# A change to a kernel

A Trainium2 kernel in raw Bass. Each change is traced through the code before it is run; then its result is given, and at the end why.

## The kernel

This version passes the check below. Parts that the changes do not touch are left out, as marked.

~~~python
from contextlib import ExitStack
import concourse.bass as bass
from concourse import mybir
F32 = mybir.dt.float32
F32R = mybir.dt.float32r
BF16 = mybir.dt.bfloat16
I32 = mybir.dt.int32
ALU = mybir.AluOpType
ACT = mybir.ActivationFunctionType
P = 128
EPS = 1e-5
MASKED = 2.0 ** 127
LAYERS = 2
FACTORS = ("WqT", "WkT", "WvT", "Wo")
# ... lines 15 to 22 stand in the diff
def item_order(graphs):
    order = [(0, b) for b in range(5)] + [(1, 0), (1, 1)]
    for b in range(5, graphs - 1):
        order += [(0, b), (1, b - 3)]
    return order[:-1] + [(0, graphs - 1)] + [(1, b) for b in range(graphs - 5, graphs)]
def gnn_two_layers(nc, x, x_t, adj, weights, out):
    B, L, D = x.shape
    LC, DC = L // P, D // P
    assert (LC, DC) == (2, 2)
# ... lines 32 to 44 stand in the diff
    UNTURNED = [k for k, (layer, b) in enumerate(ORDER) if layer == 1 and b not in TURNED]
    SCALE = -1.0 / float(D) ** 0.5
    ROOT_D = float(D) ** 0.5
    def item(k, turn):
# ... lines 49 to 55 stand in the diff
    def wait_items(eng, sem, it, lag=0):
# ... lines 57 to 62 stand in the diff
        with eng.Fori(0, TURNS) as turn:
            for k in range(FIRST, FIRST + BODY):
                slot(k, turn)
        for k in range(FIRST + BODY * TURNS, ITEMS + DRAIN):
            slot(k, 0)
    with ExitStack() as ctx:
        def sb(name, shape, dt=F32):
            return ctx.enter_context(nc.sbuf_tensor(name, shape, dt))
        def bank(name):
            return ctx.enter_context(nc.psum_tensor(name, [P, 2, 256], F32))
        def sem(name):
            return ctx.enter_context(nc.semaphore(name))
        ident = sb("ident", [P, P])
        minus_half = sb("minus_half", [P, LC])
        d_eps = sb("d_eps", [P, LC])
        a_hi = [sb(f"a_hi{l}", [P, DC, D], F32R) for l in range(LAYERS)]
        a_lo = [sb(f"a_lo{l}", [P, DC, D], F32R) for l in range(LAYERS)]
        hc_hi = [[sb(f"hc_hi{l}{i}", [P, DC, 2, L], F32R) for i in range(2)] for l in range(LAYERS)]
        hc_lo = [[sb(f"hc_lo{l}{i}", [P, DC, 2, L], F32R) for i in range(2)] for l in range(LAYERS)]
        bo = [sb(f"bo{l}", [P, D]) for l in range(LAYERS)]
        gamma = [sb(f"gamma{l}", [P, D]) for l in range(LAYERS)]
        beta = [sb(f"beta{l}", [P, D]) for l in range(LAYERS)]
        w_in = {(l, w): sb(f"w_{w}{l}", [P, DC, D]) for l in range(LAYERS) for w in FACTORS}
        xt_in = [sb(f"xt_in{i}", [P, DC, L]) for i in range(4)]
        x_in = [sb(f"x_in{i}", [P, LC, D]) for i in range(4)]
        adj_in = [sb(f"adj_in{i}", [P, LC, L], I32) for i in range(4)]
        mask = [sb(f"mask{i}", [P, LC, L], BF16) for i in range(5)]
        x_mid = [sb(f"x_mid{i}", [P, LC, D]) for i in range(4)]
        x_out = sb("x_out", [P, LC, D])
        blocks = [sb(f"blocks{i}", [P, QUADS, P]) for i in range(2)]
        xt_mid = [sb(f"xt_mid{i}", [P, QUADS, P]) for i in range(2)]
        bounce = [nc.dram_tensor(f"bounce{i}", [QUADS, QUAD, QUADS, P], F32, kind="Internal").ap() for i in range(2)]
        bounce_in = [t.rearrange("a i b e -> (a i) b e") for t in bounce]
# ... lines 96 to 104 stand in the diff
        y = [sb(f"y{i}", [P, LC, D]) for i in range(2)]
        centred = [sb(f"centred{i}", [P, LC, D]) for i in range(2)]
        normal = [sb(f"normal{i}", [P, LC, D]) for i in range(2)]
# ... lines 108 to 114 stand in the diff
        var_eps = [sb(f"var_eps{i}", [P, LC]) for i in range(2)]
        rstd = [sb(f"rstd{i}", [P, LC]) for i in range(2)]
        ps_xt, ps_h, ps_pt, ps_o = (bank(n) for n in ("ps_xt", "ps_h", "ps_pt", "ps_o"))
        ps_sv = [ctx.enter_context(nc.psum_tensor(f"ps_sv{i}", [P, LC, 2, L], F32)) for i in range(2)]
        ps_w = [[ps_sv[1][:, 0], ps_sv[1][:, 1]], [ps_xt[:], ps_sv[0][:, 0]]]
        last_out = normal[(ITEMS - 1) % 2]
        qk_loaded = [sem(f"qk_loaded{l}") for l in range(LAYERS)]
        vo_loaded = [sem(f"vo_loaded{l}") for l in range(LAYERS)]
        vec_loaded = [sem(f"vec_loaded{l}") for l in range(LAYERS)]
        xt_loaded = [sem(f"xt_loaded{i}") for i in range(4)]
        x_loaded = [sem(f"x_loaded{i}") for i in range(4)]
        adj_loaded = [sem(f"adj_loaded{i}") for i in range(4)]
        stored = sem("stored")
# ... lines 128 to 133 stand in the diff
        h_psum, pt_psum, o_psum = (sem(n) for n in ("h_psum", "pt_psum", "o_psum"))
        sv_psum = [sem(f"sv_psum{c}") for c in range(LC)]
        s_masked = [sem(f"s_masked{c}") for c in range(LC)]
        xt_hi_done, h_hi_done, v_hi_done, pt_hi_done = (
            sem(n) for n in ("xt_hi_done", "h_hi_done", "v_hi_done", "pt_hi_done"))
        xt_lo_done, h_lo_done, v_lo_done, pt_lo_done = (
            sem(n) for n in ("xt_lo_done", "h_lo_done", "v_lo_done", "pt_lo_done"))
        prob_done, inv_done, y_done, mean_done, square_done = (
            sem(n) for n in ("prob_done", "inv_done", "y_done", "mean_done", "square_done"))
        x_bias_done, centred_done, var_done, rstd_done, normal_done = (
            sem(n) for n in ("x_bias_done", "centred_done", "var_done", "rstd_done", "normal_done"))
        mask_done, xt_psum, mid_done, out_done = (sem(n) for n in ("mask_done", "xt_psum", "mid_done", "out_done"))
        last_done = sem("last_done")
        x_rows = x.rearrange("b (c p) d -> b p c d", p=P)
        xt_rows = x_t.rearrange("b (c p) l -> b p c l", p=P)
        adj_rows = adj.rearrange("b (c p) m -> b p c m", p=P)
        out_rows = out.rearrange("b (c p) d -> b p c d", p=P)
        def by_block(tile):
            return tile[:].rearrange("p f (c a j) -> p c f a j", c=LC, a=QUADS, j=QUAD)
        def of_blocks(tile):
            return tile[:].rearrange("p a (c f j) -> p c f a j", c=LC, f=DC, j=QUAD)
# ... lines 155 to 165 stand in the diff
            def load(dst, src, loaded):
                sp.dma_start(dst[:], src).then_inc(loaded, DMA)
            def load_weight(l, w, loaded):
                load(w_in[l, w], weights[l, w].rearrange("(c p) n -> p c n", p=P), loaded[l])
            def load_xt(b):
                load(xt_in[b], xt_rows[b], xt_loaded[b])
            def load_adj(b):
                load(adj_in[b], adj_rows[b], adj_loaded[b])
            def load_x(b):
                load(x_in[b], x_rows[b], x_loaded[b])
            def load_vectors(l):
                for tile, name in ((bo, "bo"), (gamma, "gamma"), (beta, "beta")):
                    load(tile[l], weights[l, name].partition_broadcast(P), vec_loaded[l])
            load_weight(0, "WqT", qk_loaded)
# ... lines 180 to 184 left out
            load_adj(0)
            load_xt(2)
            load_x(0)
            load_weight(1, "WqT", qk_loaded)
            load_weight(1, "WkT", qk_loaded)
            load_vectors(0)
            load_adj(1)
            load_xt(3)
            load_x(1)
            load_adj(2)
            load_weight(1, "WvT", vo_loaded)
            load_weight(1, "Wo", vo_loaded)
            load_x(2)
            load_adj(3)
# ... lines 199 to 222 stand in the diff
                    sp.wait_ge(last_done, i * LC + c + 1)
                    sp.dma_start(out_rows[b][:, c, :], tile[:, c, :]).then_inc(stored, DMA)
            sp.wait_ge(stored, DMA * (B - 2 + 2 * LC))
        @block.tensor
        def _(pe):
            def transpose4(dst, src):
                for f in range(2):
                    for r in range(2):
                        last = nc.tensor.transpose(dst[:, f, r * P:(r + 1) * P], src[:, r, f * P:(f + 1) * P],
                                                   ident[:])
                return last
            def product(dst, lhs_hi, lhs_lo, rhs_hi, rhs_lo):
                for r in range(2):
                    rows = slice(r * P, (r + 1) * P)
                    terms = [(h, g, f) for f in range(2)
                             for h, g in ((lhs_lo, rhs_hi), (lhs_hi, rhs_lo), (lhs_hi, rhs_hi))]
                    for i, (h, g, f) in enumerate(terms):
                        last = nc.tensor.matmul(dst[:, r, :], h[:, f, rows], g[:, f, :],
                                                start=(i == 0), stop=(i == len(terms) - 1))
                return last
            def combine_weights(l, i):
                lhs, rhs, loaded = ("WkT", "WqT", qk_loaded) if i == 0 else ("WvT", "Wo", vo_loaded)
                pe.wait_ge(loaded[l], 2 * DMA)
                if (l, i) == (1, 0):
                    pe.wait_ge(h_lo_done, 2)
                if (l, i) == (1, 1):
                    pe.wait_ge(v_lo_done, 3)
                for r in range(2):
                    for f in range(2):
                        last = nc.tensor.matmul(ps_w[l][i][:, r, :], w_in[l, lhs][:, f, r * P:(r + 1) * P],
                                                w_in[l, rhs][:, f, :], start=(f == 0), stop=(f == 1))
                last.then_inc(w_psum, 1)
            pe.wait_ge(ident_done, 1)
            for i in range(WARM_UP):
                nc.tensor.matmul(ps_xt[:, 0, 0:P], ident[:], ident[:], start=True, stop=True)
            combine_weights(0, 0)
            combine_weights(0, 1)
            def project(it, k):
                if k == 0 or k == POS[1, 0]:
                    pe.wait_ge(w_lo_done, 1 if k == 0 else 4)
                wait_items(pe, xt_lo_done, it)
                wait_items(pe, h_lo_done, it, lag=2 if k in (1, 2) else 1)
                product(h_bank(k), a_hi[it.layer], a_lo[it.layer], xt_hi[it.n4], xt_lo[it.n4]).then_inc(h_psum, 1)
            def scores_and_values(it, k):
# ... lines 267 to 271 left out
                    pe.wait_ge(w_lo_done, 6)
                wait_items(pe, h_lo_done, it)
                wait_items(pe, v_lo_done, it, lag=2)
                xh, xl, hh, hl = xt_hi[it.n4], xt_lo[it.n4], hc_hi[it.layer][it.n2], hc_lo[it.layer][it.n2]
                for c in range(LC):
                    rows = slice(c * P, (c + 1) * P)
                    terms = [(u, w, f) for f in range(DC) for u, w in ((xl, hh), (xh, hl), (xh, hh))]
                    for i, (u, w, f) in enumerate(terms):
                        last = nc.tensor.matmul(ps_sv[it.n2][:, c, :, :], u[:, f, rows], w[:, f, :, :],
                                                start=(i == 0), stop=(i == len(terms) - 1))
                    last.then_inc(sv_psum[c], 1)
            def slot(k, turn):
                it, before, after, later = (item(k + d, turn) for d in (0, -1, 1, 2))
                if after is not None:
# ... lines 286 to 292 stand in the diff
                    combine_weights(1, 1)
                if later is not None and later.layer == 1 and not later.turned:
                    if k + 2 == POS[1, 0]:
                        pe.wait_ge(w_lo_done, 4)
                    if k + 2 == UNTURNED[TURNED.start]:
                        pe.wait_ge(centred_done, IN_PLACE.stop)
                        pe.wait_ge(square_done, IN_PLACE.stop)
                    pe.wait_ge(mid_done, later.b + 1)
# ... lines 301 to 315 stand in the diff
        def _(act):
            def split_a(l):
                act.wait_ge(w_psum, 2 * l + 1)
                nc.scalar.activation(a_hi[l][:], ps_w[l][0], ACT.Copy, scale=SCALE).then_inc(w_hi_done, 1)
            def split_c(l):
                act.wait_ge(w_psum, 2 * l + 2)
                nc.scalar.activation(hc_hi[l][0][:, :, 1, :], ps_w[l][1], ACT.Copy).then_inc(w_hi_done, 1)
            def copy_c(l):
                act.wait_ge(w_hi_done, 3 * l + 2)
                nc.scalar.activation(hc_hi[l][1][:, :, 1, :], hc_hi[l][0][:, :, 1, :].bitcast(F32),
                                     ACT.Copy).then_inc(w_hi_done, 1)
            def high_half(it, psum_ready, dst, src, done):
                wait_items(act, psum_ready, it)
                nc.scalar.activation(dst, src, ACT.Copy).then_inc(done, 1)
            def high_half_of_x(it):
                wait_items(act, sv_psum[1], it, lag=4)
                if it.layer == 1 and it.turned:
                    act.wait_ge(turned_loaded[it.b2], it.due)
                    nc.scalar.activation(by_block(xt_hi[it.n4]), of_blocks(xt_mid[it.b2]),
                                         ACT.Copy).then_inc(xt_hi_done, 1)
                    return
                if it.layer == 1:
                    act.wait_ge(xt_psum, it.b + 1 if it.b < TURNED.start else it.b + 1 - len(TURNED))
                    src = ps_xt
                else:
# ... lines 341 to 364 stand in the diff
                if k == 2:
                    split_a(1)
                if k == 3:
                    split_c(1)
                    copy_c(1)
# ... lines 370 to 390 stand in the diff
            split_a(0)
            split_c(0)
            high_half_of_h(item(0, 0), 0)
            run_slots(act, slot)
        @block.vector
        def _(dve):
            nc.vector.memset(minus_half[:], -0.5).then_inc(consts_done, 1)
            nc.vector.memset(d_eps[:], D * EPS).then_inc(consts_done, 1)
            def split_a(l):
                dve.wait_ge(w_hi_done, 3 * l + 1)
                nc.vector.scalar_tensor_tensor(a_lo[l][:], ps_w[l][0], SCALE, a_hi[l][:].bitcast(F32),
                                               ALU.mult, ALU.subtract).then_inc(w_lo_done, 1)
            def split_c(l):
                dve.wait_ge(w_hi_done, 3 * l + 2)
                nc.vector.tensor_tensor(hc_lo[l][0][:, :, 1, :], ps_w[l][1],
                                        hc_hi[l][0][:, :, 1, :].bitcast(F32), ALU.subtract).then_inc(w_lo_done, 1)
            def copy_c(l):
                dve.wait_ge(w_lo_done, 3 * l + 2)
                dve.wait_ge(w_hi_done, 3 * l + 3)
                nc.vector.tensor_copy(hc_lo[l][1][:, :, 1, :],
                                      hc_lo[l][0][:, :, 1, :].bitcast(F32)).then_inc(w_lo_done, 1)
            def low_half(it, hi_done, dst, src, hi, done):
                wait_items(dve, hi_done, it)
                nc.vector.tensor_tensor(dst, src, hi.bitcast(F32), ALU.subtract).then_inc(done, 1)
            def low_half_of_h(it, k):
# ... lines 416 to 447 stand in the diff
                    nc.vector.tensor_tensor_reduce(out=ps_sv[it.n2][:, c, 0, :], in0=ps_sv[it.n2][:, c, 0, :],
                                                   in1=mask[it.mask][:, c, :], scale=1.0, scalar=3.0e38,
# ... lines 450 to 471 stand in the diff
                    low_half_of_h(after, k + 1)
# ... lines 473 to 481 stand in the diff
                if later is not None and later.layer == 1 and not later.turned:
# ... lines 483 to 490 stand in the diff
                if k == 2:
                    split_a(1)
                if k == 3:
# ... lines 494 to 505 stand in the diff
            def make_mask(it):
                dve.wait_ge(adj_loaded[it.b4], it.round * DMA + DMA)
                nc.vector.tensor_scalar(mask[it.mask][:], adj_in[it.b4][:], 0.0, MASKED, ALU.is_equal,
                                        ALU.mult).then_inc(mask_done, 1)
            split_a(0)
            split_c(0)
            low_half_of_h(item(0, 0), 0)
            make_mask(item(0, 0))
            run_slots(dve, slot)
        @block.gpsimd
        def _(pool):
            nc.gpsimd.memset(ident[:], 0.0).then_inc(ident_zero, 1)
            pool.wait_ge(ident_zero, 1)
            nc.gpsimd.affine_select(out=ident[:], in_=ident[:], compare_op=ALU.not_equal, fill=1.0, base=0,
                                    pattern=[[-1, P]], channel_multiplier=1).then_inc(ident_done, 1)
            def scale_gamma(l):
                pool.wait_ge(vec_loaded[l], 3 * DMA)
                nc.gpsimd.tensor_scalar(gamma[l][:], gamma[l][:], ROOT_D, 0.0, ALU.mult,
                                        ALU.add).then_inc(gamma_done, 1)
            def per_row(tile):
                return tile[:].unsqueeze(1).to_broadcast([P, LC, D])
            def low_half_of_x(it):
                wait_items(pool, xt_hi_done, it)
                if it.layer == 1:
                    nc.gpsimd.tensor_tensor(by_block(xt_lo[it.n4]), of_blocks(xt_mid[it.b2]),
                                            by_block(xt_hi[it.n4]).bitcast(F32), ALU.subtract).then_inc(xt_lo_done, 1)
                    return
                nc.gpsimd.tensor_tensor(xt_lo[it.n4][:], xt_in[it.b4][:], xt_hi[it.n4][:].bitcast(F32),
                                        ALU.subtract).then_inc(xt_lo_done, 1)
            low_half_of_x(item(0, 0))
            low_half_of_x(item(1, 0))
# ... lines 537 to 586 stand in the diff
            run_slots(pool, slot)
_VECTORS = ("bo", "gamma", "beta")
def kernel(**inputs):
    import numpy as _np
    import concourse.bacc as _bacc
    from concourse import mybir as _mybir
    from concourse.bass_utils import run_bass_kernel_spmd as _run
    nc = _bacc.Bacc("TRN2", target_bir_lowering=False, num_devices=1)
    arrays = {}
    def dram_in(name, a):
        a = _np.ascontiguousarray(a)
        arrays[f"in_{name}_dram"] = a
        return nc.dram_tensor(f"in_{name}_dram", a.shape, _mybir.dt.from_np(a.dtype), kind="ExternalInput").ap()
    x, adj = dram_in("x", inputs["x"]), dram_in("adj", inputs["adj"])
    x_t = dram_in("x_t", _np.transpose(inputs["x"], (0, 2, 1)))
    weights = {}
    for l in range(LAYERS):
        for w in FACTORS:
            a = inputs[f"L{l}_gnn_{w[:2]}"]
            weights[l, w] = dram_in(f"L{l}_{w}", _np.transpose(a) if w.endswith("T") else a)
        for w in _VECTORS:
            weights[l, w] = dram_in(f"L{l}_{w}", inputs[f"L{l}_gnn_{w}"])
    out = nc.dram_tensor("out_dram", inputs["x"].shape, _mybir.dt.float32, kind="ExternalOutput").ap()
# ... lines 610 to 612 left out
~~~

## The check

Each version is built for the chip and then run in the instruction-level simulator with its race detector on. The run must end, and the outputs must be finite and agree with the reference within bounds. A version can fail by a data race, a semaphore race, a deadlock, NaN or inf, wrong values, a read of memory that it has not written, or a refusal by the build. The simulator fills memory that was never written with NaN and refuses most reads of bytes that still belong to an earlier tile.

## Change 1, to the kernel above

~~~diff
--- before.py
+++ after.py
@@ -15,8 +15,9 @@
 WARM_UP = 5
 DMA = 16
 class Item:
-    def __init__(self, layer, n, b, n2, n4, b4, round, mask, turned, b2, due):
-        self.layer, self.n, self.b = layer, n, b
+    def __init__(self, layer, n, b, j, n2, n4, b4, j2, round, mask, turned, b2, due, p_turned, p_count, t2, p_due):
+        self.layer, self.n, self.b, self.j = layer, n, b, j
+        self.j2, self.p_turned, self.p_count, self.t2, self.p_due = j2, p_turned, p_count, t2, p_due
         self.turned, self.b2, self.due = turned, b2, due
         self.n2, self.n4, self.b4, self.round = n2, n4, b4, round
         self.mask = mask
@@ -32,13 +33,19 @@
     ORDER = item_order(B)
     ITEMS = len(ORDER)
     POS = {pair: k for k, pair in enumerate(ORDER)}
-    FIRST, BODY = 10, 8
+    FIRST, BODY = 18, 8
     TURNS = (ITEMS - FIRST - 9) // BODY
     assert all(ORDER[k + BODY * t] == (ORDER[k][0], ORDER[k][1] + BODY // 2 * t)
                for k in range(FIRST - 4, FIRST + BODY + 2) for t in range(TURNS))
     SPARE, SPARE_MASK = (0, B - 5), 4
     DRAIN = 2
     QUADS, QUAD = 4, 32
+    P_TURNED = [POS[1, b] for b in range(3, B - 5)]
+    FINISH = list(range(ITEMS))
+    for k in P_TURNED:
+        FINISH[k], FINISH[k + 1] = k + 1, k
+    J = {k: j for j, k in enumerate(FINISH)}
+    O_SLOT = {k: k + 1 if k not in P_TURNED else k + 3 if k < P_TURNED[-1] else k + 2 for k in range(ITEMS)}
     TURNED = range(3, B - 3)
     IN_PLACE = range(7, 56)
     EARLY = POS[0, B - 2]
@@ -49,7 +56,11 @@
         if not 0 <= k < ITEMS:
             return None
         layer, b = ORDER[k]
-        return Item(layer, n=turn * BODY + k, b=turn * (BODY // 2) + b, n2=k % 2, n4=k % 4, b4=b % 4,
+        same = [i for i in range(k) if (i in P_TURNED) == (k in P_TURNED)]
+        return Item(layer, n=turn * BODY + k, b=turn * (BODY // 2) + b, j=turn * BODY + J[k],
+                    n2=k % 2, n4=k % 4, b4=b % 4, j2=J[k] % 2,
+                    p_turned=k in P_TURNED, p_count=turn * (BODY // 2) + (len(same) + 1), t2=len(same) % 2,
+                    p_due=turn * (BODY // 4 * DMA) + (len(same) // 2 + 1) * DMA,
                     round=turn + b // 4, mask=SPARE_MASK if b in SPARE and isinstance(turn, int) else b % 4,
                     turned=b in TURNED, b2=(b - TURNED.start) % 2,
                     due=turn * (BODY // 4 * DMA) + ((b - TURNED.start) // 2 + 1) * DMA)
@@ -57,6 +68,12 @@
         if isinstance(it.n, int) and it.n - lag + 1 <= 0:
             return
         eng.wait_ge(sem, it.n + (1 - lag))
+    def wait_finish(eng, sem, it, lag=0):
+        if isinstance(it.j, int) and it.j - lag + 1 <= 0:
+            return
+        eng.wait_ge(sem, it.j + (1 - lag))
+    def finishing(k, turn):
+        return [(i, item(i, turn)) for i in FINISH if O_SLOT[i] == k]
     def run_slots(eng, slot):
         for k in range(FIRST):
             slot(k, 0)
@@ -96,9 +113,17 @@
         bounce_out = [t.rearrange("a i b e -> (i b) a e") for t in bounce]
         xt_hi = [sb(f"xt_hi{i}", [P, DC, L], F32R) for i in range(4)]
         xt_lo = [sb(f"xt_lo{i}", [P, DC, L], F32R) for i in range(4)]
-        v_hi = [sb(f"v_hi{i}", [P, LC, D], F32R) for i in range(2)]
-        v_lo = [sb(f"v_lo{i}", [P, LC, D], F32R) for i in range(2)]
+        v_hi = [sb(f"v_hi{i}", [P, LC, D], F32R) for i in range(4)]
+        v_lo = [sb(f"v_lo{i}", [P, LC, D], F32R) for i in range(4)]
         prob = sb("prob", [P, LC, L])
+        prob_b = sb("prob_b", [P, LC, DC, QUADS, QUAD])
+        p_blocks = [sb(f"p_blocks{i}", [P, QUADS, P]) for i in range(2)]
+        p_mid = [sb(f"p_mid{i}", [P, QUADS, P]) for i in range(2)]
+        p_bounce = [nc.dram_tensor(f"p_bounce{i}", [QUADS, QUAD, QUADS, P], F32, kind="Internal").ap() for i in range(2)]
+        p_bounce_in = [t.rearrange("a i b e -> (a i) b e") for t in p_bounce]
+        p_bounce_out = [t.rearrange("a i b e -> (i b) a e") for t in p_bounce]
+        pb_hi = sb("pb_hi", [P, LC, L], F32R)
+        pb_lo = sb("pb_lo", [P, LC, L], F32R)
         pt_hi = sb("pt_hi", [P, LC, L], F32R)
         pt_lo = sb("pt_lo", [P, LC, L], F32R)
         x_bias = [sb(f"x_bias{i}", [P, LC, D]) for i in range(2)]
@@ -108,7 +133,7 @@
         square = [sb(f"square{i}", [P, LC, D]) for i in range(2)]
         neg_max = [sb(f"neg_max{i}", [P, LC]) for i in range(2)]
         row_sum = [sb(f"row_sum{i}", [P, LC]) for i in range(2)]
-        row_inv = [sb(f"row_inv{i}", [P, LC]) for i in range(2)]
+        row_inv = [sb(f"row_inv{i}", [P, LC]) for i in range(4)]
         y_sum = [sb(f"y_sum{i}", [P, LC]) for i in range(2)]
         neg_mean = [sb(f"neg_mean{i}", [P, LC]) for i in range(2)]
         square_sum = [sb(f"square_sum{i}", [P, LC]) for i in range(2)]
@@ -128,6 +153,9 @@
         bounced = [sem(f"bounced{i}") for i in range(2)]
         turned_loaded = [sem(f"turned_loaded{i}") for i in range(2)]
         blocks_done = sem("blocks_done")
+        p_bounced = [sem(f"p_bounced{i}") for i in range(2)]
+        p_loaded = [sem(f"p_loaded{i}") for i in range(2)]
+        p_blocks_done, pb_hi_done, pb_lo_done = (sem(n) for n in ("p_blocks_done", "pb_hi_done", "pb_lo_done"))
         ident_zero, ident_done, consts_done, gamma_done = (
             sem(n) for n in ("ident_zero", "ident_done", "consts_done", "gamma_done"))
         w_psum, w_hi_done, w_lo_done = (sem(n) for n in ("w_psum", "w_hi_done", "w_lo_done"))
@@ -155,11 +183,11 @@
         def h_bank(k):
             return ps_xt if k == 1 else ps_h
         def o_bank(k):
-            if k in IN_PLACE:
-                return (ps_o, ps_xt)[k % 2]
+            if J[k] in IN_PLACE:
+                return (ps_o, ps_xt)[J[k] % 2]
             return ps_h if k == ITEMS - 1 else ps_o
         def y_of(k, it):
-            return o_bank(k) if k in IN_PLACE else y[it.n2]
+            return o_bank(k) if J[k] in IN_PLACE else y[it.j2]
         block = ctx.enter_context(nc.Block())
         @block.sync
         def _(sp):
@@ -199,24 +227,30 @@
             load_x(3)
             load_vectors(1)
             def slot(k, turn):
-                old = item(k - 2, turn)
+                old, before = item(k - 2, turn), item(k - 1, turn)
+                if before is not None and before.p_turned:
+                    sp.wait_ge(p_blocks_done, before.p_count)
+                    sp.dma_start(p_bounce_in[before.t2], p_blocks[before.t2][:]).then_inc(p_bounced[before.t2], DMA)
                 if old is not None and old.layer == 0 and ORDER[k - 2][1] + 4 < B:
                     wait_items(sp, xt_lo_done, old)
                     load(xt_in[old.b4], xt_rows[old.b + 4], xt_loaded[old.b4])
-                    wait_items(sp, x_bias_done, old)
+                    wait_finish(sp, x_bias_done, old)
                     load(x_in[old.b4], x_rows[old.b + 4], x_loaded[old.b4])
                     sp.wait_ge(mask_done, old.b + 1)
                     load(adj_in[old.b4], adj_rows[old.b + 4], adj_loaded[old.b4])
-                mid = item(k - 3, turn)
-                if mid is not None and mid.layer == 0 and mid.turned:
-                    sp.wait_ge(blocks_done, mid.b - (TURNED.start - 1))
-                    sp.dma_start(bounce_in[mid.b2], blocks[mid.b2][:]).then_inc(bounced[mid.b2], DMA)
-                if mid is not None and mid.layer == 1 and k - 3 < ITEMS - 2:
-                    sp.wait_ge(out_done, mid.b + 1)
-                    sp.dma_start(out_rows[mid.b], x_out[:]).then_inc(stored, DMA)
-                if mid is not None and mid.layer == 0 and mid.turned:
-                    sp.wait_ge(bounced[mid.b2], mid.due)
-                    sp.dma_start(xt_mid[mid.b2][:], bounce_out[mid.b2]).then_inc(turned_loaded[mid.b2], DMA)
+                for i, mid in finishing(k - 2, turn):
+                    if mid.layer == 1 and J[i] < ITEMS - 2:
+                        sp.wait_ge(out_done, mid.b + 1)
+                        sp.dma_start(out_rows[mid.b], x_out[:]).then_inc(stored, DMA)
+                if before is not None and before.p_turned:
+                    sp.wait_ge(p_bounced[before.t2], before.p_due)
+                    sp.dma_start(p_mid[before.t2][:], p_bounce_out[before.t2]).then_inc(p_loaded[before.t2], DMA)
+                for i, mid in finishing(k - 2, turn):
+                    if mid.layer == 0 and mid.turned:
+                        sp.wait_ge(blocks_done, mid.b - (TURNED.start - 1))
+                        sp.dma_start(bounce_in[mid.b2], blocks[mid.b2][:]).then_inc(bounced[mid.b2], DMA)
+                        sp.wait_ge(bounced[mid.b2], mid.due)
+                        sp.dma_start(xt_mid[mid.b2][:], bounce_out[mid.b2]).then_inc(turned_loaded[mid.b2], DMA)
             run_slots(sp, slot)
             for i, (b, tile) in enumerate(((B - 2, x_out), (B - 1, last_out))):
                 for c in range(LC):
@@ -286,7 +320,7 @@
                     project(after, k + 1)
                 if k == 1:
                     combine_weights(1, 0)
-                if before is not None:
+                if before is not None and not before.p_turned:
                     wait_items(pe, prob_done, before)
                     transpose4(ps_pt, prob).then_inc(pt_psum, 1)
                 if k == 3:
@@ -301,15 +335,19 @@
                     transpose4(ps_xt, x_mid[later.b4]).then_inc(xt_psum, 1)
                 if it is not None:
                     scores_and_values(it, k)
-                if before is not None:
-                    wait_items(pe, pt_lo_done, before)
-                    wait_items(pe, v_lo_done, before)
-                    if IN_PLACE.start + 2 < k <= IN_PLACE.stop + 1:
-                        wait_items(pe, centred_done, before, lag=2)
-                        wait_items(pe, square_done, before, lag=2)
+                for i, end in finishing(k, turn):
+                    if end.p_turned:
+                        pe.wait_ge(pb_lo_done, end.p_count)
                     else:
-                        wait_items(pe, y_done, before, lag=2 if k == ITEMS else 1)
-                    product(o_bank(k - 1), pt_hi, pt_lo, v_hi[before.n2], v_lo[before.n2]).then_inc(o_psum, 1)
+                        pe.wait_ge(pt_lo_done, end.p_count)
+                    wait_items(pe, v_lo_done, end)
+                    if IN_PLACE.start + 2 <= J[i] <= IN_PLACE.stop:
+                        wait_finish(pe, centred_done, end, lag=2)
+                        wait_finish(pe, square_done, end, lag=2)
+                    else:
+                        wait_finish(pe, y_done, end, lag=2 if J[i] == ITEMS - 1 else 1)
+                    p_hi, p_lo = (pb_hi, pb_lo) if end.p_turned else (pt_hi, pt_lo)
+                    product(o_bank(i), p_hi, p_lo, v_hi[end.n4], v_lo[end.n4]).then_inc(o_psum, 1)
             project(item(0, 0), 0)
             run_slots(pe, slot)
         @block.scalar
@@ -341,24 +379,37 @@
                     act.wait_ge(xt_loaded[it.b4], it.round * DMA + DMA)
                     src = xt_in[it.b4]
                 nc.scalar.activation(xt_hi[it.n4][:], src[:], ACT.Copy).then_inc(xt_hi_done, 1)
+            def high_half_of_p(it):
+                act.wait_ge(p_loaded[it.t2], it.p_due)
+                nc.scalar.activation(by_block(pb_hi), of_blocks(p_mid[it.t2]), ACT.Copy).then_inc(pb_hi_done, 1)
+            def prob_of(it, c):
+                return prob_b[:, c].rearrange("p f b i -> p f i b") if it.p_turned else prob[:, c, :]
+            def scores_of(it, c):
+                scores = ps_sv[it.n2][:, c, 0, :]
+                return scores.rearrange("p (f i b) -> p f i b", f=DC, b=QUADS) if it.p_turned else scores
             def high_half_of_h(it, k):
                 high_half(it, h_psum, hc_hi[it.layer][it.n2][:, :, 0, :], h_bank(k)[:], h_hi_done)
             def slot(k, turn):
-                it, before, after, later, old, added = (item(k + d, turn) for d in (0, -1, 1, 2, -2, -4))
+                it, before, after, later, third = (item(k + d, turn) for d in (0, -1, 1, 2, -3))
+                if third is not None and third.p_turned:
+                    high_half_of_p(third)
                 if later is not None and (later.layer == 0 or later.turned and k >= EARLY):
                     high_half_of_x(later)
                 if after is not None:
                     high_half_of_h(after, k + 1)
                 if k == 0:
                     copy_c(0)
-                if before is not None:
-                    high_half(before, pt_psum, pt_hi[:], ps_pt[:], pt_hi_done)
-                if old is not None:
-                    wait_items(act, mean_done, old)
+                if before is not None and not before.p_turned:
+                    act.wait_ge(pt_psum, before.p_count)
+                    nc.scalar.activation(pt_hi[:], ps_pt[:], ACT.Copy).then_inc(pt_hi_done, 1)
+                for i, old in finishing(k - 1, turn):
+                    wait_finish(act, mean_done, old)
+                    if J[i] > IN_PLACE.stop:
+                        wait_finish(act, var_done, old, lag=2)
                     for c in range(LC):
-                        last = nc.scalar.activation(square[old.n2][:, c, :], y_of(k - 2, old)[:, c, :], ACT.Square,
-                                                    bias=neg_mean[old.n2][:, c:c + 1],
-                                                    accum_out=square_sum[old.n2][:, c:c + 1])
+                        last = nc.scalar.activation(square[old.j2][:, c, :], y_of(i, old)[:, c, :], ACT.Square,
+                                                    bias=neg_mean[old.j2][:, c:c + 1],
+                                                    accum_out=square_sum[old.j2][:, c:c + 1])
                     last.then_inc(square_done, 1)
                 if later is not None and later.layer == 1 and not (later.turned and k >= EARLY):
                     high_half_of_x(later)
@@ -370,21 +421,23 @@
                 if it is not None:
                     for c in range(LC):
                         wait_items(act, s_masked[c], it)
-                        last = nc.scalar.activation(prob[:, c, :], ps_sv[it.n2][:, c, 0, :], ACT.Exp, scale=-1.0,
+                        last = nc.scalar.activation(prob_of(it, c), scores_of(it, c), ACT.Exp, scale=-1.0,
                                                     bias=neg_max[it.n2][:, c:c + 1],
                                                     accum_out=row_sum[it.n2][:, c:c + 1])
                         if c == LC - 1:
                             last.then_inc(prob_done, 1)
-                        last = nc.scalar.activation(v_hi[it.n2][:, c, :], ps_sv[it.n2][:, c, 1, :], ACT.Copy)
+                        last = nc.scalar.activation(v_hi[it.n4][:, c, :], ps_sv[it.n2][:, c, 1, :], ACT.Copy)
                     last.then_inc(v_hi_done, 1)
-                if k - 2 in IN_PLACE:
-                    wait_items(act, rstd_done, old)
-                    wait_items(act, centred_done, old)
-                    if k >= 4:
-                        act.wait_ge(mid_done if added.layer == 0 else out_done, added.b + 1)
+                for i, old in finishing(k - 1, turn):
+                    if J[i] not in IN_PLACE:
+                        continue
+                    added = item(FINISH[J[i] - 2], turn)
+                    wait_finish(act, rstd_done, old)
+                    wait_finish(act, centred_done, old)
+                    act.wait_ge(mid_done if added.layer == 0 else out_done, added.b + 1)
                     for c in range(LC):
-                        last = nc.scalar.activation(normal[old.n2][:, c, :], centred[old.n2][:, c, :], ACT.Identity,
-                                                    scale=rstd[old.n2][:, c:c + 1])
+                        last = nc.scalar.activation(normal[old.j2][:, c, :], centred[old.j2][:, c, :], ACT.Identity,
+                                                    scale=rstd[old.j2][:, c:c + 1])
                     last.then_inc(normal_done, 1)
             high_half_of_x(item(0, 0))
             high_half_of_x(item(1, 0))
@@ -416,32 +469,37 @@
                 low_half(it, h_hi_done, hc_lo[it.layer][it.n2][:, :, 0, :], h_bank(k)[:],
                          hc_hi[it.layer][it.n2][:, :, 0, :], h_lo_done)
             def low_half_of_pt(it):
-                low_half(it, pt_hi_done, pt_lo[:], ps_pt[:], pt_hi[:], pt_lo_done)
+                dve.wait_ge(pt_hi_done, it.p_count)
+                nc.vector.tensor_tensor(pt_lo[:], ps_pt[:], pt_hi[:].bitcast(F32), ALU.subtract).then_inc(pt_lo_done, 1)
+            def blocks_of_p(it):
+                wait_items(dve, prob_done, it)
+                nc.vector.transpose(p_blocks[it.t2][:].rearrange("p b (q j) -> p q b j", j=QUAD),
+                                    prob_b[:].rearrange("p c f b i -> p (c f) b i")).then_inc(p_blocks_done, 1)
             def urgent(k):
                 return k < ITEMS and ORDER[k][0] == 0 and POS[1, ORDER[k][1]] - k == 5
             def centre(it, k):
-                wait_items(dve, normal_done, it, lag=2)
+                wait_finish(dve, normal_done, it, lag=2)
                 if k in (0, POS[1, 0]):
                     dve.wait_ge(gamma_done, ORDER[k][0] + 1)
-                wait_items(dve, square_done if k in IN_PLACE else mean_done, it)
+                wait_finish(dve, square_done if J[k] in IN_PLACE else mean_done, it)
                 for c in range(LC):
-                    last = nc.vector.scalar_tensor_tensor(centred[it.n2][:, c, :], y_of(k, it)[:, c, :],
-                                                          neg_mean[it.n2][:, c:c + 1], gamma[it.layer][:],
+                    last = nc.vector.scalar_tensor_tensor(centred[it.j2][:, c, :], y_of(k, it)[:, c, :],
+                                                          neg_mean[it.j2][:, c:c + 1], gamma[it.layer][:],
                                                           ALU.add, ALU.mult)
                 last.then_inc(centred_done, 1)
             def finish(it, dst, free):
-                wait_items(dve, rstd_done, it)
-                wait_items(dve, centred_done, it)
+                wait_finish(dve, rstd_done, it)
+                wait_finish(dve, centred_done, it)
                 dve.wait_ge(*free)
                 for c in range(LC):
-                    nc.vector.scalar_tensor_tensor(dst[:, c, :], centred[it.n2][:, c, :], rstd[it.n2][:, c:c + 1],
+                    nc.vector.scalar_tensor_tensor(dst[:, c, :], centred[it.j2][:, c, :], rstd[it.j2][:, c:c + 1],
                                                    beta[1][:], ALU.mult, ALU.add).then_inc(last_done, 1)
             def mask_scores(it, before, c):
                 if it is not None:
                     wait_items(dve, sv_psum[c], it)
                     dve.wait_ge(mask_done, it.b + 1)
                 if before is not None:
-                    last = nc.vector.reciprocal(row_inv[before.n2][:, c:c + 1], row_sum[before.n2][:, c:c + 1])
+                    last = nc.vector.reciprocal(row_inv[before.n4][:, c:c + 1], row_sum[before.n2][:, c:c + 1])
                     if c == LC - 1:
                         last.then_inc(inv_done, 1)
                 if it is not None:
@@ -450,22 +508,22 @@
                                                    op0=ALU.add, op1=ALU.min,
                                                    accum_out=neg_max[it.n2][:, c:c + 1]).then_inc(s_masked[c], 1)
             def slot(k, turn):
-                it, before, after, later, old = (item(k + d, turn) for d in (0, -1, 1, 2, -2))
+                it, before, after, later = (item(k + d, turn) for d in (0, -1, 1, 2))
                 if k == ITEMS:
                     low_half_of_pt(before)
-                if old is not None:
-                    wait_items(dve, square_done, old, lag=2)
+                for i, old in finishing(k - 1, turn):
+                    wait_finish(dve, square_done, old, lag=2)
                     wait_items(dve, inv_done, old)
-                    wait_items(dve, o_psum, old)
-                    wait_items(dve, x_bias_done, old)
+                    wait_finish(dve, o_psum, old)
+                    wait_finish(dve, x_bias_done, old)
                     for c in range(LC):
-                        last = nc.vector.scalar_tensor_tensor(y_of(k - 2, old)[:, c, :], o_bank(k - 2)[:, c, :],
-                                                              row_inv[old.n2][:, c:c + 1], x_bias[old.n2][:, c, :],
-                                                              ALU.mult, ALU.add, accum_out=y_sum[old.n2][:, c:c + 1])
+                        last = nc.vector.scalar_tensor_tensor(y_of(i, old)[:, c, :], o_bank(i)[:, c, :],
+                                                              row_inv[old.n4][:, c:c + 1], x_bias[old.j2][:, c, :],
+                                                              ALU.mult, ALU.add, accum_out=y_sum[old.j2][:, c:c + 1])
                     last.then_inc(y_done, 1)
-                    wait_items(dve, y_done, old)
+                    wait_finish(dve, y_done, old)
                     for c in range(LC):
-                        last = nc.vector.tensor_scalar(neg_mean[old.n2][:, c:c + 1], y_sum[old.n2][:, c:c + 1],
+                        last = nc.vector.tensor_scalar(neg_mean[old.j2][:, c:c + 1], y_sum[old.j2][:, c:c + 1],
                                                        -1.0 / D, None, ALU.mult)
                     last.then_inc(mean_done, 1)
                 if after is not None:
@@ -473,9 +531,13 @@
                 if k == 0:
                     copy_c(0)
                 if before is not None and k < ITEMS:
-                    low_half_of_pt(before)
-                if old is not None and urgent(k - 2):
-                    centre(old, k - 2)
+                    if before.p_turned:
+                        blocks_of_p(before)
+                    else:
+                        low_half_of_pt(before)
+                for i, old in finishing(k - 1, turn):
+                    if urgent(i):
+                        centre(old, i)
                 if it is not None and it.layer == 0 and k > 0:
                     make_mask(it)
                 mask_scores(it, before, 0)
@@ -483,8 +545,9 @@
                     wait_items(dve, xt_lo_done, later, lag=1)
                     low_half(later, xt_hi_done, xt_lo[later.n4][:], ps_xt[:], xt_hi[later.n4][:], xt_lo_done)
                 mask_scores(it, before, 1)
-                if old is not None and not urgent(k - 2):
-                    centre(old, k - 2)
+                for i, old in finishing(k - 1, turn):
+                    if not urgent(i):
+                        centre(old, i)
                 if k == ITEMS + 1:
                     finish(item(ITEMS - 2, 0), x_out, (stored, DMA * (B - 2)))
                     finish(old, last_out, (out_done, B - 2))
@@ -494,12 +557,13 @@
                     split_c(1)
                     copy_c(1)
                 if it is not None:
-                    low_half(it, v_hi_done, v_lo[it.n2][:], ps_sv[it.n2][:, :, 1, :], v_hi[it.n2][:], v_lo_done)
-                mid = item(k - 3, turn)
-                if mid is not None and mid.layer == 0 and mid.turned:
+                    low_half(it, v_hi_done, v_lo[it.n4][:], ps_sv[it.n2][:, :, 1, :], v_hi[it.n4][:], v_lo_done)
+                for i, mid in finishing(k - 2, turn):
+                    if mid.layer == 1 or not mid.turned:
+                        continue
                     dve.wait_ge(mid_done, mid.b + 1)
-                    if ORDER[k - 3][1] >= TURNED.start + 2:
-                        wait_items(dve, xt_lo_done, item(POS[1, ORDER[k - 3][1] - 2], turn))
+                    if ORDER[i][1] >= TURNED.start + 2:
+                        wait_items(dve, xt_lo_done, item(POS[1, ORDER[i][1] - 2], turn))
                     nc.vector.transpose(blocks[mid.b2][:].rearrange("p b (q j) -> p q b j", j=QUAD),
                                         x_mid[mid.b4][:].rearrange("p c (f i b) -> p (c f) b i", f=DC, b=QUADS, i=QUAD)
                                         ).then_inc(blocks_done, 1)
@@ -537,50 +601,59 @@
             scale_gamma(0)
             pool.wait_ge(consts_done, 2)
             def add_beta(it, k, turn):
-                wait_items(pool, normal_done, it)
+                wait_finish(pool, normal_done, it)
                 if it.layer == 0:
                     if ORDER[k][1] >= 4:
                         wait_items(pool, xt_lo_done, item(POS[1, ORDER[k][1] - 4], turn))
-                    nc.gpsimd.tensor_tensor(x_mid[it.b4][:], normal[it.n2][:], per_row(beta[0]),
+                    nc.gpsimd.tensor_tensor(x_mid[it.b4][:], normal[it.j2][:], per_row(beta[0]),
                                             ALU.add).then_inc(mid_done, 1)
                 else:
                     if not isinstance(it.b, int) or it.b > 0:
                         pool.wait_ge(stored, it.b * DMA)
-                    nc.gpsimd.tensor_tensor(x_out[:], normal[it.n2][:], per_row(beta[1]),
+                    nc.gpsimd.tensor_tensor(x_out[:], normal[it.j2][:], per_row(beta[1]),
                                             ALU.add).then_inc(out_done, 1)
+            def low_half_of_p(it):
+                pool.wait_ge(pb_hi_done, it.p_count)
+                nc.gpsimd.tensor_tensor(by_block(pb_lo), of_blocks(p_mid[it.t2]), by_block(pb_hi).bitcast(F32),
+                                        ALU.subtract).then_inc(pb_lo_done, 1)
             def slot(k, turn):
-                it, later, old, mid = (item(k + d, turn) for d in (0, 2, -2, -3))
-                if k - 3 in IN_PLACE:
-                    add_beta(mid, k - 3, turn)
+                third, later = item(k - 3, turn), item(k + 2, turn)
+                for i, mid in finishing(k - 2, turn):
+                    if J[i] in IN_PLACE:
+                        add_beta(mid, i, turn)
+                if third is not None and third.p_turned:
+                    low_half_of_p(third)
                 early = later is not None and (later.layer == 0 or later.turned and k >= EARLY)
                 if early:
                     if k + 1 in UNTURNED:
                         wait_items(pool, xt_lo_done, later, lag=1)
                     low_half_of_x(later)
-                if old is not None:
-                    wait_items(pool, square_done, old)
-                    nc.gpsimd.tensor_tensor(var_eps[old.n2][:], square_sum[old.n2][:], d_eps[:],
+                for i, old in finishing(k - 1, turn):
+                    wait_finish(pool, square_done, old)
+                    nc.gpsimd.tensor_tensor(var_eps[old.j2][:], square_sum[old.j2][:], d_eps[:],
                                             ALU.add).then_inc(var_done, 1)
-                    wait_items(pool, var_done, old)
-                    nc.gpsimd.tensor_tensor(rstd[old.n2][:], var_eps[old.n2][:], minus_half[:],
+                    wait_finish(pool, var_done, old)
+                    nc.gpsimd.tensor_tensor(rstd[old.j2][:], var_eps[old.j2][:], minus_half[:],
                                             ALU.pow).then_inc(rstd_done, 1)
                 if later is not None and later.turned and not early:
                     low_half_of_x(later)
-                if old is not None and k - 2 not in IN_PLACE and k - 2 < ITEMS - 2:
-                    wait_items(pool, rstd_done, old)
-                    wait_items(pool, centred_done, old)
-                    nc.gpsimd.tensor_tensor(normal[old.n2][:], centred[old.n2][:],
-                                            rstd[old.n2][:].unsqueeze(2).to_broadcast([P, LC, D]),
+                for i, old in finishing(k - 1, turn):
+                    if J[i] in IN_PLACE or J[i] >= ITEMS - 2:
+                        continue
+                    wait_finish(pool, rstd_done, old)
+                    wait_finish(pool, centred_done, old)
+                    nc.gpsimd.tensor_tensor(normal[old.j2][:], centred[old.j2][:],
+                                            rstd[old.j2][:].unsqueeze(2).to_broadcast([P, LC, D]),
                                             ALU.mult).then_inc(normal_done, 1)
-                    add_beta(old, k - 2, turn)
-                if it is not None:
+                    add_beta(old, i, turn)
+                for i, it in finishing(k + 1, turn):
                     if it.layer == 0:
                         pool.wait_ge(x_loaded[it.b4], it.round * DMA + DMA)
                     else:
                         pool.wait_ge(mid_done, it.b + 1)
-                    wait_items(pool, y_done, it, lag=2)
+                    wait_finish(pool, y_done, it, lag=2)
                     src = x_in[it.b4] if it.layer == 0 else x_mid[it.b4]
-                    nc.gpsimd.tensor_tensor(x_bias[it.n2][:], src[:], per_row(bo[it.layer]),
+                    nc.gpsimd.tensor_tensor(x_bias[it.j2][:], src[:], per_row(bo[it.layer]),
                                             ALU.add).then_inc(x_bias_done, 1)
                 if k == 1:
                     scale_gamma(1)
~~~

### Trace

1. Hunks, in order.
   - `Item` gains `j`, `j2`, `p_turned`, `p_count`, `t2`, `p_due`.
   - `FIRST` goes from 10 to 18; `P_TURNED`, `FINISH`, `J`, `O_SLOT` are new.
   - `wait_finish` and `finishing` are new.
   - `v_hi`, `v_lo` and `row_inv` grow to four slots. New: `prob_b`, `p_blocks`, `p_mid`, DRAM `p_bounce`, `pb_hi`, `pb_lo`, seven semaphores.
   - `o_bank` and `y_of` go by `J`.
   - SP: probability bounce added, stores re-slotted, x bounce moved to the end of its slot.
   - PE: no transpose for turned items; products follow `finishing`.
   - ACT: `high_half_of_p`, Exp into `prob_b`, square and normal by `j2`, a `var_done` wait.
   - DVE: `blocks_of_p`, `y`, mean and centre by finish order.
   - Pool: `low_half_of_p`, `x_bias`, var, normal and beta by finish order.

2. Order. B is not printed; `IN_PLACE = range(7, 56)` fits B = 32, ITEMS = 64. Then (0,b) sits at 2b-3 and (1,b) at 2b+4 in the middle. `P_TURNED` is 10, 12, ..., 56. J[10]=11, J[11]=10, J[56]=57, J[57]=56. Products: slot 10 item 9, slot 11 none, 12 item 11, 13 item 10, 14 item 13, 15 item 12, ..., 57 item 54, 58 items 57 then 56, 59 item 58. Increments therefore come in J order. TURNS = (64-27)//8 = 4, loop slots 18..49. Each turn holds four turned and four other items, so `p_count` steps by 4, each `p_due` by 32, and the parities hold.

3. Is the transposed data right? Exp writes `prob_b[p,c,f,b,i]` from score column f*128+4i+b. The existing x path reads `"p c (f i b) -> p (c f) b i"`, the same element order. The bounce and `by_block(pb_hi)` match `xt_hi`, so partition 4i+b, chunk f, column l hold the transpose, as `transpose4(ps_pt, prob)` would. Exp now accumulates over three free dims into one column. The Trainium skill's activation-table page says the accumulator adds results along the free dim; the sum covers the same 256 values. Operands are SBUF or PSUM for ACT, SBUF for DVE and Pool, so no Pool operand is in PSUM.

4. Can `prob_b` be overwritten early? Item 12's Exp follows `wait_items(act, s_masked[c], it)`. DVE issues that increment in slot 12, after `blocks_of_p(10)` in slot 11. VectorE's queue is strict FIFO, per the Trainium skill's PSUM page. The wait therefore covers the read. `blocks_of_p` waits `prob_done`, which also covers the reciprocal's `row_sum`.

5. Bounce buffers, items 10 and 14 (both `t2` 0). SP waits `p_blocks_done`, writes DRAM, waits `p_bounced`, then loads `p_mid`. ACT waits `p_loaded` in slot 13 before Exp of item 14. DVE's `blocks_of_p(14)` waits that Exp, so the DMA out of `p_blocks` has ended. SP's next DRAM write waits on that DVE op, so the old DRAM read has ended too. Pool's read of `p_mid` for 10 precedes `pb_lo_done`, which PE awaits in slot 13; PE's slot 14 `h_psum` then gates ACT. The reload is ordered, and no two DMAs on one of these semaphores are in flight together.

6. `pb_hi` and `pb_lo` have one copy. PE reads them in slot 13. ACT rewrites `pb_hi` in slot 15, after slot 14's `h_psum`, issued by PE after that product; the Trainium skill says matmuls complete in program order. Pool rewrites `pb_lo` only after `pb_hi_done`. Both are covered.

7. `v_hi[n4]`: item 10's copy is read in slot 13 and rewritten for item 14 after `sv_psum` of 14, later on PE. For 56 the read is slot 58, the rewrite item 60. `row_inv[n4]`: written in slot 11, read by `y` in slot 14, rewritten in slot 15, all DVE. `inv_done` correctly remains in item order. `x_mid` for (1,3): `x_bias` in Pool slot 12, overwrite for (0,7) in Pool slot 14.

8. Reused statistics. `neg_mean` and `y_sum` are protected by `square_done` lag 2; `centred` by `normal_done` lag 2; `x_bias` by `y_done` lag 2. For in-place items ACT waits `rstd_done` before the next `square_sum` write. After J=56 that protection ends and two items share a slot. The added `wait_finish(act, var_done, old, lag=2)` covers J=57 onward; J=56 follows ACT's `rstd_done` wait for J=54.

9. Banks. J=7..55 alternate `ps_xt` and `ps_o`; PE waits centred and square at lag 2 from J=9 through J=56. J=56 and J=57 both use `ps_o`; product 56 waits `y_done` >= 57, thus item 57's `y` has left the bank. Slot 59's `ps_xt` transpose waits both counts >= 56, covering J=55.

10. Does slot 58 deadlock? Product 56 waits `pb_lo_done`, but `third` reaches 56 only in slot 59 of ACT and Pool. ACT slot 58 needs PE's project 59, pt transpose of 57 and scores of 58, all before the products. Pool slot 57's `x_bias` for 56 needs `y_done` >= 56, item 54's `y` in DVE slot 58; that needs product 54 and `x_bias` from Pool slot 56, both ahead. Pool slot 58's `x_bias` for 58 needs `y_done` >= 57, item 57's `y` in DVE slot 59. That needs product 57, which PE issues first since `FINISH` lists 57 before 56. DVE then waits for product 56; Pool goes on to slot 59, beta of 54 needs ACT's slot 58 normal, ACT slot 59 starts with `high_half_of_p(56)`, and Pool completes it. The cycle is broken.

11. Steady and final slots. SP slot 11 waits DVE slot 11 and Pool slot 11, then loads for ACT slot 13. x bounces fall in even slots: (0,7), item 11, goes in slot 14, and item 18 needs it in slot 16. At slot 65 `finishing(64)` is item 63, so the leaked `old` used by `finish(old, last_out, ...)` is 63 with `j2` 1, matching `last_out`. Item 57's urgent centre comes before 56's, keeping J order. `normal_done` passes from ACT (J=55) to Pool (J=56) after Pool's beta wait.

12. Space. Printed tiles come to about 182 KiB per partition of about 208 usable, including 22 KiB new. The semaphores stay under the 256 on the core, of which some are reserved.

13. Weighing. No fault was found. The riskiest access is item 56's late `pb_lo` read in slot 58, closed by `FINISH` putting 57 first and by `y_done` counts that need only item 57. Residual doubt: unprinted B and the accumulator's acceptance of a multi-dim pattern. The forecast is that the version passes.

Verdict before the run: it passes the check (chance of passing: 81 in 100).

### Result

The version passed the check.

## Why change 1 passed

A near version failed with a data race:

~~~text
RaceCondition: Single-core race (core 0)
WRITE(square_sum0) without proper synchronization with prior op READ(square_sum0) which is Pool instruction #326, but this WRITE is only synchronized with Pool instructions through #325.
Prior Instruction I-5064 :  PL TensorTensor wait:S[square_done]>=57 out=[dt.float32@var_eps0_set:[[2, 128], [1, 2]]] in=[dt.float32@square_sum0_set:[[2, 128], [1, 2]], dt.float32@d_eps_set:[[2, 128], [1, 2]]] op=AluOpType.add  update:S[var_done]++1
[cut]
~~~

From that version to this one:

~~~diff
--- before.py
+++ after.py
@@ -405,4 +405,6 @@
                 for i, old in finishing(k - 1, turn):
                     wait_finish(act, mean_done, old)
+                    if J[i] > IN_PLACE.stop:
+                        wait_finish(act, var_done, old, lag=2)
                     for c in range(LC):
                         last = nc.scalar.activation(square[old.j2][:, c, :], y_of(i, old)[:, c, :], ACT.Square,
~~~

The weak point was `square_sum`, two copies indexed by `j2`. ACT's `accum_out=square_sum[old.j2]` overwrites what Pool read two finishes earlier for `var_eps`. In-place items (J 7 to 55) are covered because ACT waits `rstd_done`. Elsewhere the old order did it: Pool's slot k ran the variance of item k-2 before `x_bias` of item k, and y, the mean and the square hung on that `x_bias`.

The swap breaks that chain for J=57, which J=55's `rstd_done` still covers, and for J=58, which has no other cover. With B = 32 (inferred), J=56 is item 57: its product is in slot 58, its variance in Pool slot 59. `x_bias` for item 58 (J=58) is issued in Pool slot 58, earlier, so `mean_done` for J=58 says nothing of that read.

The near version lacks `wait_finish(act, var_done, old, lag=2)`. Its message names the Pool read with `S[square_done]>=57`, which is J=56, and a write ordered only through #325, one short of #326. The writer's J is not named; likely it is J=58. For J=58 the added line waits for `var_done` of at least 57, exactly that read's increment. The rule, a rewrite must be ordered after the earlier read, comes from the message.

The trace in hindsight. The forecast was right. Step 8 decided it: it saw that the `rstd_done` cover ends, that two items share a slot, and that the `var_done` wait covers what follows. It did not spell out that J=58 is the square left bare: J=57 is already covered through J=55's `rstd_done`. Recounted: TURNS 4, 22 KiB new, about 182 KiB printed, seven semaphores. Steps 2 and 7 to 11 rest on an inferred B = 32, which the message's 57 fits. Step 13 put `pb_lo` first, while the near run failed at `square_sum`. The pass settles its doubt about the accumulator's multi-dim pattern for the build and simulator only; on the chip it is not run.

To carry over. When a change swaps the finishing order of items that share two-slot statistics, recheck at the end of the swapped run whether each rewrite still follows the read two finishes earlier, including orderings that came only through another buffer's semaphore chain.
